# A change to a kernel

A Trainium2 kernel in raw Bass. Each change is traced through the code before it is run; then its result is given, and at the end why.

## The inputs

From the reference program:

~~~python
kernel_name = 'mk_decoder_postln_d2_seqx_r4_0d7c41'
~~~

The reference program's inputs, by name, type and shape:

~~~text
x: float32 [4, 512, 256]
ctx_1024: float32 [4, 1601, 256]
mask_BxS2_bk0: bool [4, 1601]
L0_attn_Wqkv: float32 [256, 768]
L0_attn_bqkv: float32 [768]
L0_attn_Wout: float32 [256, 256]
L0_attn_bout: float32 [256]
L0_attn_omega: float32 [2, 16, 16, 32]
L0_attn_quad_nodes: float32 [2]
L0_attn_quad_weights: float32 [2]
L0_xattn_W: float32 [256, 512]
L0_xattn_b: float32 [256]
L0_ffn_Wr: float32 [256, 8]
L0_ffn_br: float32 [8]
L0_ffn_ln_g: float32 [256]
L0_ffn_ln_b: float32 [256]
L0_ffn_W1: float32 [8, 256, 1024]
L0_ffn_b1: float32 [8, 1024]
L0_ffn_W2: float32 [8, 1024, 256]
L0_ffn_b2: float32 [8, 256]
L1_attn_in_proj_weight: float32 [3072, 256]
L1_attn_in_proj_bias: float32 [3072]
L1_attn_out_proj_weight: float32 [256, 1024]
L1_attn_out_proj_bias: float32 [256]
L1_xattn_kv_gate: float32 []
L1_xattn_gamma_media: float32 [256]
L1_xattn_beta_media: float32 [256]
L1_xattn_gamma_lat: float32 [256]
L1_xattn_beta_lat: float32 [256]
L1_xattn_Wq: float32 [256, 512]
L1_xattn_Wk: float32 [256, 512]
L1_xattn_Wv: float32 [256, 512]
L1_xattn_Wout: float32 [512, 256]
L1_ffn_gate_w: float32 [256, 8]
L1_ffn_w1: float32 [8, 256, 1024]
L1_ffn_b1: float32 [8, 1024]
L1_ffn_w2: float32 [8, 1024, 256]
L1_ffn_b2: float32 [8, 256]
~~~

## The kernel

This version passes the check below. Parts that the changes do not touch are left out, as marked.

~~~python
from contextlib import ExitStack
import numpy as np
import concourse.bass as bass
from concourse import mybir
F32 = mybir.dt.float32
F32R = mybir.dt.float32r
I32 = mybir.dt.int32
U32 = mybir.dt.uint32
U8 = mybir.dt.uint8
ALU = mybir.AluOpType
ACT = mybir.ActivationFunctionType
AX_X = mybir.AxisListType.X
P = 128
B, S, D = 4, 512, 256
KD = D // P
J = S // P
T = B * J
LN_EPS = 1e-5
E, F = 8, 1024
# ... lines 20 to 25 left out
def layer0_attention(nc, sc, g):
    ctx = ExitStack()
    numbers = g["a_sems"] = []
    with ctx:
        def sb(name, shape, dt=F32):
            return ctx.enter_context(nc.sbuf_tensor("a_" + name, shape, dt))
        def sem(name):
            s = ctx.enter_context(nc.semaphore("a_" + name))
            numbers.append(s.num)
            return s
# ... lines 36 to 77 left out
        mv = sb("mv", [P, 4, 2])
        ve = sb("ve", [P, 4])
        rs = sb("rs", [P, 4])
# ... lines 81 to 110 left out
        def uses(g_, place):
            b, s = g_ // J + 1, g_ % J
            made = []
# ... lines 114 to 197 left out
        def _(pool):
            n = [0]
            def link(ins):
                n[0] += 1
                ins.then_inc(pchain, 1)
                pool.wait_ge(pchain, n[0])
# ... lines 204 to 208 left out
            nc.gpsimd.tensor_scalar(fscale[:, 3:4], nodes[:, 0:1], 0.0, 2.0, ALU.max, ALU.mult).then_inc(consts, 1)
            nc.gpsimd.tensor_scalar(fscale[:, 1:2], nodes[:, 0:1], -1.0, None, ALU.mult).then_inc(consts, 1)
            nc.gpsimd.tensor_scalar(fscale[:, 2:3], nodes[:, 1:2], 0.0, 1.0 / M0, ALU.max, ALU.mult).then_inc(consts, 1)
            pool.wait_ge(consts, 5)
            nc.gpsimd.tensor_tensor(fscale[:, 0:1], fscale[:, 3:4], g["half"][:], ALU.pow).then_inc(consts, 1)
            def square(t):
# ... lines 215 to 217 left out
                nc.gpsimd.tensor_tensor(sq[:, t % 2, :], qk[:, t % J, :], qk[:, t % J, :], ALU.mult).then_inc(squared, 1)
            def scale(t):
# ... lines 220 to 223 left out
            def residual_input(b):
# ... lines 225 to 227 left out
                nc.gpsimd.tensor_tensor(x, x, bout[:, None, :].to_broadcast([P, J, D]), ALU.add).then_inc(xres_ready, 1)
            def rstd(i, t, mv_ready, ready):
                at = 2 * i + t % 2
                pool.wait_ge(mv_ready, t + 1)
                link(nc.gpsimd.tensor_scalar(ve[:, at:at + 1], mv[:, at, 1:2], LN_EPS, None, ALU.add))
                nc.gpsimd.tensor_tensor(rs[:, at:at + 1], ve[:, at:at + 1], g["mhalf"][:], ALU.pow).then_inc(ready, 1)
# ... lines 234 to 258 left out
        def _(act):
# ... lines 260 to 292 left out
            def turned(dst):
                turns[0] += 1
                act.wait_ge(turn_done, turns[0])
                nc.scalar.copy(dst[:], PS[:, TURN, 0:D].rearrange("p (k n) -> p k n", k=KD)).then_inc(turn_moved, 1)
# ... lines 297 to 315 left out
        def _(dve):
            n = [0]
            wides, outs = [0], [0]
            def token(ins):
                n[0] += 1
                ins.then_inc(chain, 1)
                return n[0]
            def link(ins):
                dve.wait_ge(chain, token(ins))
            def mean(b, k):
# ... lines 326 to 329 left out
                nc.vector.reduce_sum(csum[:, k:k + 1], ctxT[:], AX_X).then_inc(mean_ready, 1)
# ... lines 331 to 359 left out
            def clip(use):
# ... lines 361 to 370 left out
                nc.vector.tensor_scalar(dst, dst, fscale[:, 2:3], None, ALU.mult).then_inc(q_ready, 1)
# ... lines 372 to 405 left out
            def statistics(i, t, r, ready):
                at = 2 * i + t % 2
                link(nc.vector.bn_stats(bn[:, at, :], r))
                nc.vector.bn_aggr(mv[:, at, :], bn[:, at, :]).then_inc(ready, 1)
            def first_residual(t):
# ... lines 411 to 416 left out
                nc.vector.tensor_tensor(r, PS[:, OUT, 0:D], X[:, t, :], ALU.add).then_inc(out_read, 1)
                dve.wait_ge(out_read, outs[0])
                statistics(0, t, r, mv1_ready)
            def second_residual(t):
# ... lines 421 to 426 left out
                nc.vector.tensor_tensor(r, PS[:, OUT, 0:D], x1pb[:, t % 2, :], ALU.add).then_inc(out_read, 1)
                dve.wait_ge(out_read, outs[0])
                statistics(1, t, r, mv2_ready)
            def first_norm(t):
# ... lines 431 to 435 left out
                nc.vector.tensor_scalar(x1[:, t % 2, :], r1[:, t % 2, :], mv[:, at, 0:1], rs[:, at:at + 1],
                                        ALU.subtract, ALU.mult).then_inc(x1_ready, 1)
            def second_norm(t):
                dve.wait_ge(rs2_ready, t + 1)
                at = 2 + t % 2
                nc.vector.tensor_scalar(X[:, t, :], r2[:, t % 2, :], mv[:, at, 0:1], rs[:, at:at + 1],
                                        ALU.subtract, ALU.mult).then_inc(x2_ready, 1)
            def logits(t):
                outs[0] += 1
                dve.wait_ge(out_done, outs[0])
                nc.vector.tensor_tensor(LG[:, t, :], PS[:, OUT, 0:E], brt[:], ALU.add).then_inc(out_read, 1)
            def context(b):
                outs[0] += 1
                dve.wait_ge(out_done, outs[0])
                nc.vector.tensor_tensor(pb[:, b % 2, :], PS[:, OUT, 0:D], bx[:], ALU.add).then_inc(out_read, 1)
# ... lines 451 to 497 left out
        def _(pe):
            turns, wides, outs = [0], [0], [0]
            def fill(use):
# ... lines 501 to 515 left out
                elif kind == "f":
# ... lines 517 to 520 left out
                    half, at = p // 4, slice(64 * (p % 4 // 2), 64 * (p % 4 // 2) + 64)
# ... lines 522 to 531 left out
            def scores(t, k):
                b, first, pair = t // J, t % J // 2 * 2, 4 * (t % 2)
# ... lines 534 to 551 left out
            def weigh(t):
                b, first, pair = t // J, t % J // 2 * 2, 4 * (t % 2)
                later = first > 0
                if t >= 1:
                    pe.wait_ge(av_moved, t)
                if later:
                    pe.wait_ge(wide_read, WIDE_USE["S", b] + 1)
                pe.wait_ge(zeroed, 3)
                pe.wait_ge(masked, 2 * ROUNDS * (t + 1))
                for h in range(2):
                    def out(i, c):
                        return PS[32 * i:32 * i + HW0, AV, 2 * P * h + c:2 * P * (h + 1)]
                    for i in range(4):
                        nc.tensor.matmul(out(i, 0), v1[:, b % 2, first, 2 * (pair + i) + h, :], even[:, h, i, :],
                                         start=True, stop=False)
                    if later:
                        for i in range(4):
                            nc.tensor.matmul(out(i, 0), state[:, pair + i, h, :],
                                             qfT[:, b % 2, pair + i, first * P:(first + 2) * P], start=False, stop=False)
                    for i in range(4):
                        mm = nc.tensor.matmul(out(i, P), v1[:, b % 2, first + 1, 2 * (pair + i) + h, :], odd[:, h, i, :],
                                              start=False, stop=True)
                mm.then_inc(av_done, 1)
# ... lines 575 to 667 left out
        def sb(name, shape, dt=F32):
            return ctx.enter_context(nc.sbuf_tensor("f%d_%s" % (layer, name), shape, dt))
        def sem(name):
            return ctx.enter_context(nc.semaphore("f%d_%s" % (layer, name)))
# ... lines 672 to 688 left out
def dispatch(nc, g, layer, slot, tile_expert, gates, load_expert, b1, b2, b_loaded):
# ... lines 690 to 695 left out
    with ctx:
        def sb(name, shape, dt=F32):
            return ctx.enter_context(nc.sbuf_tensor("d%d_%s" % (layer, name), shape, dt))
        def sem(name):
            return ctx.enter_context(nc.semaphore("d%d_%s" % (layer, name)))
        before = sb("before", [P, P])
# ... lines 702 to 720 left out
        at = sb("at", [P, TC, E])
# ... lines 722 to 727 left out
        stats_ready, rs_ready, xn_done, xn_ready = sem("stats_ready"), sem("rs_ready"), sem("xn_done"), sem("xn_ready")
        if layer == 0:
# ... lines 730 to 733 left out
            mv = sb("mv", [P, T, 2])
            rs = sb("rs", [P, T])
# ... lines 736 to 747 left out
        def _(pool):
# ... lines 749 to 759 left out
            if layer == 0:
                pool.wait_ge(stats_ready, T)
                nc.gpsimd.tensor_scalar(rs[:], mv[:, :, 1], LN_EPS, None, ALU.add).then_inc(rs_ready, 1)
                pool.wait_ge(rs_ready, 1)
                nc.gpsimd.tensor_tensor(rs[:], rs[:], g["mhalf"][:].to_broadcast([P, T]), ALU.pow).then_inc(rs_ready, 1)
# ... lines 765 to 775 left out
        def _(act):
            act.wait_ge(ex_in, 1)
            if C == 1:
                nc.scalar.activation(ex[:], ex[:], ACT.Exp).then_inc(ex_done, 1)
            else:
                nc.scalar.activation(gd[:], gd[:], ACT.Exp).then_inc(ex_done, 1)
        @block.vector
        def _(dve):
            n = [0]
            def link(ins):
                n[0] += 1
                ins.then_inc(chain, 1)
                dve.wait_ge(chain, n[0])
            dve.wait_ge(consts, 6)
            link(nc.vector.tensor_scalar(less[:], iotaf[:, 0:E], -100.0, None, ALU.add))
            for c in range(C):
                src = LG if c == 0 else lg2
                link(nc.vector.reduce_max(top[:, c, :], src[:], AX_X))
                link(nc.vector.tensor_tensor(eq[:], src[:], top[:, c, :, None].to_broadcast([P, T, E]), ALU.is_equal))
                link(nc.vector.tensor_scalar(cand[:], eq[:], -100.0, None, ALU.mult))
                link(nc.vector.tensor_tensor(cand[:], cand[:], iotaf[:, None, 0:E].to_broadcast([P, T, E]), ALU.add))
                link(nc.vector.tensor_reduce(low[:], cand[:], AX_X, ALU.min))
                ins = nc.vector.tensor_tensor(oh[:, :, c, :], less[:, None, :].to_broadcast([P, T, E]),
                                              low[:, :, None].to_broadcast([P, T, E]), ALU.is_equal)
                if c < C - 1:
                    link(ins)
                    link(nc.vector.tensor_scalar(lg2[:], oh[:, :, c, :], -1e30, None, ALU.mult))
                    link(nc.vector.tensor_tensor(lg2[:], lg2[:], LG[:], ALU.add))
                else:
                    ins.then_inc(oh_ready, 1)
            if C == 1:
                nc.vector.tensor_tensor(ex[:], LG[:], top[:, 0, :, None].to_broadcast([P, T, E]),
# ... lines 808 to 810 left out
            if layer == 0:
                for t in range(T):
                    nc.vector.bn_stats(bn[:, t, :], X[:, t, :]).then_inc(bchain, 1)
                for t in range(T):
                    dve.wait_ge(bchain, t + 1)
                    nc.vector.bn_aggr(mv[:, t, :], bn[:, t, :]).then_inc(stats_ready, 1)
            dve.wait_ge(ex_done, 1)
            if C == 1:
                link(nc.vector.reduce_sum(gd[:], ex[:], AX_X))
                link(nc.vector.reciprocal(gates[:, :, 0], gd[:]))
            else:
                link(nc.vector.tensor_scalar(low[:], gd[:], 1.0, None, ALU.add))
                link(nc.vector.reciprocal(gates[:, :, 0], low[:]))
                link(nc.vector.tensor_tensor(gates[:, :, 1], gates[:, :, 0], gd[:], ALU.mult))
# ... lines 825 to 828 left out
            link(nc.vector.tensor_tensor_scan(flat(cum), flat(again), flat(tot), 0.0, ALU.mult, ALU.add))
            link(nc.vector.tensor_scalar(slotf[:, 0:T], iotaf[:, 0:T], float(P), None, ALU.mult))
            link(nc.vector.tensor_tensor(more[:], cum[:, :, TC - 1:TC].to_broadcast([P, E, T]),
                                         slotf[:, None, 0:T].to_broadcast([P, E, T]), ALU.is_gt))
            link(nc.vector.reduce_sum(ntile[:], more[:], AX_X))
            link(nc.vector.tensor_tensor_scan(tend[:], ones[:, 0:E], ntile[:], 0.0, ALU.mult, ALU.add))
            link(nc.vector.tensor_tensor(row0[:], tend[:], ntile[:], ALU.subtract))
            link(nc.vector.tensor_scalar(row0[:], row0[:], float(P), None, ALU.mult))
            link(nc.vector.tensor_tensor(base[:], cum[:], tot[:], ALU.subtract))
            link(nc.vector.tensor_tensor(base[:], base[:], row0[:, :, None].to_broadcast([P, E, TC]), ALU.add))
            link(nc.vector.tensor_tensor(at[:], PS[:, 0, 0:TC * E].rearrange("p (n e) -> p n e", e=E),
                                         base[:].rearrange("p e n -> p n e"), ALU.add))
            link(nc.vector.tensor_tensor(at[:], at[:], oh[:].rearrange("p t c e -> p (t c) e"), ALU.mult))
            link(nc.vector.reduce_sum(slotf[:], at[:], AX_X))
            nc.vector.tensor_copy(slot[:], slotf[:]).then_inc(slot_ready, 1)
            if layer == 0:
                dve.wait_ge(rs_ready, 2)
                dve.wait_ge(ln_loaded, 32)
                for t in range(T):
                    link(nc.vector.tensor_scalar(xn[:, t, :], X[:, t, :], mv[:, t, 0:1], rs[:, t:t + 1],
                                                 ALU.subtract, ALU.mult))
                    link(nc.vector.tensor_tensor(xn[:, t, :], xn[:, t, :], lng[:], ALU.mult))
                    nc.vector.tensor_tensor(xn[:, t, :], xn[:, t, :], lnb[:], ALU.add).then_inc(xn_ready, 1)
            link(nc.vector.tensor_tensor(past[:], iotaf[:, :, None].to_broadcast([P, NT + 2, E]),
                                         tend[:, None, :].to_broadcast([P, NT + 2, E]), ALU.is_ge))
            link(nc.vector.reduce_sum(tef[:], past[:], AX_X))
# ... lines 855 to 863 left out
def multiply(nc, g, layer, w1, w2, b1, b2, tile_expert, load_expert, w_loaded, b_loaded):
# ... lines 865 to 871 left out
    with ctx:
        def sb(name, shape, dt=F32):
            return ctx.enter_context(nc.sbuf_tensor("m%d_%s" % (layer, name), shape, dt))
        def sem(name):
            return ctx.enter_context(nc.semaphore("m%d_%s" % (layer, name)))
        own = sb("own", [P, KD * F])
# ... lines 878 to 883 left out
        own_ready = sem("own_ready")
# ... lines 885 to 916 left out
        def _(pe):
# ... lines 918 to 924 left out
            def hidden(i):
                pe.wait_ge(own_ready, i + 1)
# ... lines 927 to 929 left out
                for c in range(KF):
                    for k in range(KD):
                        mm = nc.tensor.matmul(PS[:, HB + 2 * (i % 2) + c // 4, (c % 4) * P:(c % 4 + 1) * P],
                                              own[:, k * F + c * P:k * F + (c + 1) * P], xT[:, i % 2, k, :],
# ... lines 934 to 957 left out
        def activate(eng, i, e):
# ... lines 959 to 961 left out
            for c in range(KF):
                src = PS[:, HB + 2 * (i % 2) + c // 4, (c % 4) * P:(c % 4 + 1) * P]
                bias = b1[:, bass.ds(e * KF + c, 1)]
                if layer == 0:
                    ins = nc.vector.tensor_scalar(hT[:, i % 2, c, :], src, bias, 0.0, ALU.add, ALU.max)
# ... lines 967 to 970 left out
        def _(act):
            def turned(i):
                act.wait_ge(xT_done, i + 1)
                if i >= 2:
                    act.wait_ge(h_done, i - 1)
                nc.scalar.copy(xT[:, i % 2], PS[:, XB + i % 2, 0:D].rearrange("p (k n) -> p k n", k=KD)).then_inc(xT_ready, 1)
            act.wait_ge(b_loaded, 32)
            turned(0)
            turned(1)
            for i in range(NT):
                if i + 2 < NT:
                    turned(i + 2)
# ... lines 983 to 985 left out
        def _(dve):
            def fetch(i):
# ... lines 988 to 992 left out
                nc.vector.tensor_copy(own[:], w1[:, bass.ds(e * (KD * F), KD * F)]).then_inc(own_ready, 1)
            dve.wait_ge(b_loaded, 32)
            fetch(0)
            for i in range(NT + 1):
# ... lines 997 to 1000 left out
                if i >= 1:
# ... lines 1002 to 1005 left out
                    nc.vector.tensor_tensor(y[:, (i - 1) % 2, :], PS[:, YB + (i - 1) % 2, 0:D], b2[:, bass.ds(e * D, D)], ALU.add)\
                        .then_inc(y_ready, 1)
def collect(nc, g, layer, slot, gates, room):
# ... lines 1009 to 1013 left out
    with ctx:
        def sb(name, shape, dt=F32):
            return ctx.enter_context(nc.sbuf_tensor("c%d_%s" % (layer, name), shape, dt))
        def sem(name):
            return ctx.enter_context(nc.semaphore("c%d_%s" % (layer, name)))
        yg = room[:, 0:T * C * D].rearrange("p (t c d) -> p t c d", t=T, c=C)
        bn, mv, ve, rs = sb("bn", [P, T, 6]), sb("mv", [P, T, 2]), sb("ve", [P, T]), sb("rs", [P, T])
        gathered = [sem("gathered%d" % i) for i in range(T // GROUP)]
        chain, stats_ready, rs_ready = sem("chain"), sem("stats_ready"), sem("rs_ready")
# ... lines 1023 to 1026 left out
        def _(sp):
            if layer == 1:
                for q in range(T // GROUP):
                    sp.wait_ge(x_ready, q + 1)
                    at = slice(q * GROUP, (q + 1) * GROUP)
# ... lines 1032 to 1034 left out
        def _(pool):
            for q in range(T // GROUP + LAG):
# ... lines 1037 to 1041 left out
                if q >= LAG:
                    at = slice((q - LAG) * GROUP, (q - LAG + 1) * GROUP)
                    pool.wait_ge(stats_ready, q - LAG + 1)
                    nc.gpsimd.tensor_scalar(ve[:, at], mv[:, at, 1], LN_EPS, None, ALU.add).then_inc(ve_ready, 1)
                    pool.wait_ge(ve_ready, q - LAG + 1)
                    nc.gpsimd.tensor_tensor(rs[:, at], ve[:, at], g["mhalf"][:].to_broadcast([P, GROUP]), ALU.pow)\
                        .then_inc(rs_ready, 1)
        @block.vector
        def _(dve):
            n = [0]
            def link(ins):
                n[0] += 1
                ins.then_inc(chain, 1)
                dve.wait_ge(chain, n[0])
            for q in range(T // GROUP + LAG):
                if q < T // GROUP:
                    dve.wait_ge(gathered[q], 16 * GROUP * C)
                    tiles = range(q * GROUP, (q + 1) * GROUP)
                    for c in range(C):
                        for t in tiles:
                            ins = nc.vector.scalar_tensor_tensor(X[:, t, :], yg[:, t, c, :], gates[:, t, c:c + 1],
                                                                 X[:, t, :], ALU.mult, ALU.add)
# ... lines 1064 to 1067 left out
                    for t in tiles:
                        ins = nc.vector.bn_aggr(mv[:, t, :], bn[:, t, :])
                    ins.then_inc(stats_ready, 1)
                if q >= LAG:
                    dve.wait_ge(rs_ready, q - LAG + 1)
                    for t in range((q - LAG) * GROUP, (q - LAG + 1) * GROUP):
                        ins = nc.vector.tensor_scalar(X[:, t, :], X[:, t, :], mv[:, t, 0:1], rs[:, t:t + 1],
                                                      ALU.subtract, ALU.mult)
# ... lines 1076 to 1078 left out
H1, HD1 = 16, 64
P1 = H1 * HD1
NB1 = 3 * P1 + D
BF16 = mybir.dt.bfloat16
def layer1_weights(nc, ctx, g):
    w = g["l1_w"] = ctx.enter_context(nc.sbuf_tensor("l1_w", [P, KD, 3 * P1], F32))
# ... lines 1085 to 1089 left out
    def prepare(pool, chain):
        whole = w[0:1].rearrange("p k n -> p (k n)")[:, 0:NB1]
        first = w[0:1].rearrange("p k n -> p (k n)")[:, NB1:NB1 + NB1 // 2].bitcast(BF16)
        n = [0]
        def link(ins):
            n[0] += 1
            ins.then_inc(chain, 1)
            pool.wait_ge(chain, n[0])
        pool.dma_start(whole, g["L1_attn_b"][0:1, :]).then_inc(b_loaded, 16)
        pool.wait_ge(g["consts"], g["n_consts"])
        link(nc.gpsimd.tensor_copy(ones3[:], g["ones"][0:3, :]))
        pool.wait_ge(b_loaded, 16)
        for i in range(3):
            if i >= 1:
                pool.wait_ge(sent, 16 * i)
            link(nc.gpsimd.tensor_copy(first, whole))
            pool.dma_start(bias[i:i + 1, :], first).then_inc(sent, 16)
            if i < 2:
                link(nc.gpsimd.tensor_tensor(whole, whole, first, ALU.subtract))
        pool.wait_ge(sent, 48)
        for k in range(KD):
            for part in range(3):
                at = slice(part * P1, (part + 1) * P1)
                pool.dma_start(w[:, k, at], g["L1_attn_w"][:, k, at]).then_inc(loaded, 16)
        g["l1_loads"] = 3 * KD
    g["l1_prepare"] = prepare
def layer1_attention(nc, top, g):
    ctx = ExitStack()
    with ctx:
        def sb(name, shape, dt=F32):
            return ctx.enter_context(nc.sbuf_tensor("l1_" + name, shape, dt))
        def sem(name):
            return ctx.enter_context(nc.semaphore("l1_" + name))
        PS, X, ident = g["PS"], g["X"], g["ident"]
        w, w_loaded = g["l1_w"], g["l1_loaded"]
        wo = sb("wo", [P, KF, D])
        wo_loaded = sem("wo_loaded")
        RING, PB, OB = 4, 4, 6
        bias, ones3, bias_sent = g["l1_bias"], g["l1_ones3"], g["l1_bias_sent"]
# ... lines 1129 to 1137 stand in the diff
        r = sb("r", [P, B, D])
        bn, mv, ve, rs = sb("bn", [P, B, 6]), sb("mv", [P, B, 2]), sb("ve", [P, B]), sb("rs", [P, B])
# ... lines 1140 to 1146 stand in the diff
        TURNED = B // 2
        CHUNKS = [(s, n) for s in range(B) for n in range(4)] + [(s, n) for s in range(B) for n in (4, 5)]
        USES = TURNED + len(CHUNKS)
        QK = TURNED + 4 * B
        PAIRS = sorted(((s, t) for s in range(B) for t in range(B)), key=max)
        POOL_PAIRS = (2, 5, 8, 11, 14)
        NP = len(POOL_PAIRS)
        def tile(s, grp):
            return X[:, s * J + grp, :]
        def heads(grp, s, part):
# ... lines 1157 to 1169 stand in the diff
            g["clear"](sp, 1)
        @block.gpsimd
        def _(pool):
            for grp in range(J):
# ... lines 1174 to 1188 stand in the diff
            def move(grp, u):
                n = grp * USES + u
                act.wait_ge(ring_done, n + 1)
                if u < TURNED:
                    dst = xT[:, 2 * u:2 * u + 2].rearrange("p s k n -> p (s k n)")
                else:
                    s, m = CHUNKS[u - TURNED]
                    dst = qkv[:, grp % 2, s, m * 512:(m + 1) * 512]
                    if grp >= 2 and u == TURNED:
                        act.wait_ge(o_ready, (grp - 1) * B)
# ... lines 1199 to 1215 stand in the diff
                n = grp * B + s
                act.wait_ge(oT_done, n + 1)
                if n >= 2:
                    act.wait_ge(proj_done, n - 1)
                nc.scalar.copy(oT[:, s % 2].rearrange("p c n -> p (c n)"),
# ... lines 1221 to 1241 stand in the diff
            def token(ins):
                n[0] += 1
                ins.then_inc(chain, 1)
                return n[0]
# ... lines 1246 to 1261 stand in the diff
                s, t = PAIRS[i]
# ... lines 1263 to 1274 stand in the diff
                    if i < B * B and i not in POOL_PAIRS:
                        if own(i) >= 2:
# ... lines 1277 to 1317 stand in the diff
            def fill(grp, u):
                n = grp * USES + u
                if n >= RING:
                    pe.wait_ge(ring_free, n - RING + 1)
                bank = PS[:, n % RING, :]
                if u < TURNED:
                    for i in range(2):
                        for k in range(KD):
                            mm = nc.tensor.transpose(bank[:, (i * KD + k) * P:(i * KD + k + 1) * P],
                                                     tile(2 * u + i, grp)[:, k * P:(k + 1) * P], ident[:])
                else:
                    s, m = CHUNKS[u - TURNED]
                    if u == TURNED:
                        pe.wait_ge(ring_free, grp * USES + TURNED)
                    at = slice(m * 512, (m + 1) * 512)
                    nc.tensor.matmul(bank, ones3[:], bias[:, at], start=True, stop=False)
                    for k in range(KD):
                        mm = nc.tensor.matmul(bank, xT[:, s, k, :], w[:, k, at], start=False, stop=(k == KD - 1))
                mm.then_inc(ring_done, 1)
            def turn_out(grp, s):
                n = grp * B + s
                pe.wait_ge(o_ready, n + 1)
                if n >= 1:
                    pe.wait_ge(oT_ready, n)
                for c in range(KF):
                    mm = nc.tensor.transpose(PS[:, OB + c // 4, (c % 4) * P:(c % 4 + 1) * P],
                                             o[:, s, c * P:(c + 1) * P], ident[:])
                mm.then_inc(oT_done, 1)
            def project(grp, s):
                pe.wait_ge(oT_ready, grp * B + s + 1)
# ... lines 1348 to 1352 left out
                nc.tensor.matmul(out, ones3[:], bias[:, 3 * P1:NB1], start=True, stop=False)
                for c in range(KF):
                    mm = nc.tensor.matmul(out, oT[:, s % 2, c, :], wo[:, c, :], start=False, stop=(c == KF - 1))
                mm.then_inc(proj_done, 1)
            pe.wait_ge(w_loaded, 16 * g["l1_loads"])
            pe.wait_ge(bias_sent, 48)
            for u in range(USES):
                fill(0, u)
            for grp in range(J):
                if grp + 1 < J:
                    for u in range(USES):
# ... lines 1364 to 1372 left out
def layer1_cross(nc, top, g):
# ... lines 1374 to 1386 left out
    NPC = len(PIECES)
# ... lines 1388 to 1392 left out
    with ctx:
        def sb(name, shape, dt=F32):
            return ctx.enter_context(nc.sbuf_tensor("x_" + name, shape, dt))
        def sem(name):
            return ctx.enter_context(nc.semaphore("x_" + name))
# ... lines 1398 to 1406 left out
        NS = CT + J
        bn, mv, ve, rs = sb("bn", [P, NS, 6]), sb("mv", [P, NS, 2]), sb("ve", [P, NS]), sb("rs", [P, NS])
# ... lines 1409 to 1426 left out
        stats_ready, eps_added, rs_ready, ln_ready = sem("stats_ready"), sem("eps_added"), sem("rs_ready"), sem("ln_ready")
# ... lines 1428 to 1432 left out
        summed, av_done, o_ready = sem("summed"), sem("av_done"), sem("o_ready")
# ... lines 1434 to 1444 left out
        def uses(s, gi):
            made = []
            if s == -1:
                if gi == 0:
                    for i in range(len(CGROUPS)):
                        made += turns(0, i)
                    made += [("q", 0, 0)] + [("K", 0, 0, c) for c in range(NG)]
                return made
            b, i = s // UB, s % UB
            p = i // 2
            if exists(s):
                if i % 2 == 0:
                    made += [("K", b, p, NG - 1)] if gi == 0 and s > 0 else []
                    made.append(("V", b, p, gi))
                else:
                    nb, np_ = (b, p + 1) if p + 1 < PAIRS_X else (b + 1, 0)
                    if nb < B:
                        made.append(("K", nb, np_, gi - 1) if gi >= 1 else ("q", nb, np_))
                at = (i - TURN_SLOT) * NG + gi
                if b + 1 < B and 0 <= at < KD * len(CGROUPS):
                    made.append(("N", b + 1) + divmod(at, KD))
            if b >= 1:
                if i == 2 and gi in (2, 4):
                    made.append(("O", b - 1, gi // 2 - 1))
                if i in (4, 5) and gi in (1, 3):
                    made.append(("x" if gi == 1 else "L", b - 1, i - 4))
            return made
# ... lines 1472 to 1500 left out
        def key_cols(c):
            return slice(EDGES[c] * P, EDGES[c + 1] * P)
        def piece_of(t):
            return next(k for k, (lo, hi) in enumerate(PIECES) if lo <= t < hi)
        def scores_at(u, t):
            k = piece_of(t)
            first = 2 * ((u * NPC + k) % 2)
            at = t - PIECES[k][0]
            return first, slice(at * QN, (at + 1) * QN)
# ... lines 1510 to 1533 left out
        def _(pool):
            def rstd(b):
                pool.wait_ge(stats_ready, b + 1)
                nc.gpsimd.tensor_scalar(ve[:], mv[:, :, 1], LN_EPS, None, ALU.add).then_inc(eps_added, 1)
                pool.wait_ge(eps_added, b + 1)
                nc.gpsimd.tensor_tensor(rs[:], ve[:], g["mhalf"][:].to_broadcast([P, NS]), ALU.pow).then_inc(rs_ready, 1)
            def rstd_out(b):
                pool.wait_ge(mv2_ready, J * (b + 1))
                nc.gpsimd.tensor_scalar(ve2[:], mv2[:, :, 1], LN_EPS, None, ALU.add).then_inc(eps2_added, 1)
                pool.wait_ge(eps2_added, b + 1)
                nc.gpsimd.tensor_tensor(rs2[:], ve2[:], g["mhalf"][:].to_broadcast([P, J]), ALU.pow).then_inc(rs2_ready, 1)
            nc.gpsimd.memset(mv[:, CT - 1, :], 1.0).then_inc(consts, 1)
            nc.gpsimd.memset(kvT[:, :, :, KEYS:KT * P], 0.0).then_inc(consts, 1)
            def add_up(u, k):
# ... lines 1548 to 1551 left out
                if k < 7:
                    first = tile[:, 0:2, :] if k == 0 else total2[:]
                    ins = nc.gpsimd.tensor_tensor(total2[:], first, tile[:, 2 * k + 2:2 * k + 4, :], ALU.add)
                elif k == 7:
                    if u >= 1:
                        pool.wait_ge(av_done, u * NG)
                    ins = nc.gpsimd.tensor_tensor(total[:], total2[:, 0, :], total2[:, 1, :], ALU.add)
                else:
                    ins = nc.gpsimd.tensor_tensor(total[:], total[:], tile[:, KT - 1, :], ALU.add)
                ins.then_inc(summed, 1)
            rstd(0)
            for s in SLOTS:
                b, i = s // UB, s % UB
                for gi in range(NG):
                    if s >= 0 and i == 3 and gi == 0 and b + 1 < B:
                        rstd(b + 1)
                    if s >= 0 and i == 3 and gi == 0 and b >= 1:
                        rstd_out(b - 1)
                    for u, ks_ in ((s - 2, {0: (4, 5), 1: (6, 7, 8)}), (s - 1, {1: (0,), 2: (1, 2), 3: (3,)})):
                        if exists(u) and u < UNITS - 1:
                            for k in ks_.get(gi, ()):
                                add_up(u, k)
        @block.scalar
        def _(act):
            def move(use):
                act.wait_ge(ring_done, USE[use] + 1)
                src = bank(use)
                if use[0] == "N":
# ... lines 1580 to 1586 left out
                    ins = nc.scalar.activation(dst, src[:, 0:wd], ACT.Identity, bias=cols[:, at + KD + k:at + KD + k + 1],
                                               scale=cols[:, at + k:at + k + 1])
# ... lines 1589 to 1597 left out
                else:
                    _, b, half = use
                    if (b, half) > (0, 0):
                        act.wait_ge(ring_done, USE[("L", b - 1, 1) if half == 0 else ("L", b, 0)] + 1)
                    ins = nc.scalar.copy(x5T[:].rearrange("p j k n -> p (j k n)"), src)
                ins.then_inc(moved, 1)
            def exponent(u, c):
                act.wait_ge(lowered, u * NPC + LOWERED[c])
                p_ = pt[:, u % 2, EDGES[c]:EDGES[c + 1], :]
                nc.scalar.activation(p_, p_, ACT.Exp).then_inc(exp_done, 1)
            act.wait_ge(w_loaded, 16 * 6)
            act.wait_ge(mask_ready, 1)
            for s in SLOTS:
                for gi in range(NG):
# ... lines 1612 to 1618 left out
                    if exists(s):
                        b = s // UB
                        for t in TILES[gi]:
# ... lines 1622 to 1625 left out
                            first, half = scores_at(s, t)
                            nc.scalar.activation(pt[:, s % 2, t, :].rearrange("p (h n) -> p h n", h=2),
                                                 PS[:, first:first + 2, half], ACT.Identity,
# ... lines 1629 to 1632 left out
        def _(dve):
            n = [0]
            def token(ins):
                n[0] += 1
                ins.then_inc(chain, 1)
                return n[0]
            def link(ins):
                dve.wait_ge(chain, token(ins))
            def stats(b, i):
# ... lines 1642 to 1644 left out
                return token(nc.vector.bn_stats(bn[0:np_, i, :], src))
            def aggregate(b, i, after):
                _, _, np_ = source(b, i)
                dve.wait_ge(chain, after)
                ins = nc.vector.bn_aggr(mv[0:np_, i, :], bn[0:np_, i, :])
                if i == NS - 1:
                    ins.then_inc(stats_ready, 1)
            def normalise(b, i):
                src, dst, np_ = source(b, i)
                if i == 0:
                    dve.wait_ge(rs_ready, b + 1)
                nc.vector.tensor_scalar(dst, src, mv[0:np_, i, 0:1], rs[0:np_, i:i + 1], ALU.subtract, ALU.mult)\
                    .then_inc(ln_ready, 1)
            def gate(b):
                dve.wait_ge(moved, MOVED[last_turn(b)])
                for k in range(KD):
                    ins = nc.vector.tensor_scalar(kvT[:, b % 2, k, S2:KEYS], latT[:, k, :], cols[:, 4 * KD:4 * KD + 1], None, ALU.mult)
                ins.then_inc(gated, 1)
            def taken(use):
                src = bank(use)
                dve.wait_ge(ring_done, USE[use] + 1)
                if use[0] == "O":
                    _, b, half = use
                    for i in range(2):
                        j = 2 * half + i
                        x = X[:, b * J + j, :]
                        ins = nc.vector.tensor_tensor(x, src[:, i * D:(i + 1) * D], x, ALU.add)
                        if i == 0:
                            first = token(ins)
                    ins.then_inc(read, 1)
                    for i in range(2):
                        j = 2 * half + i
                        if i == 0:
                            dve.wait_ge(chain, first)
# ... lines 1679 to 1682 left out
                else:
                    first = use[1] * J + 2 * use[2]
# ... lines 1685 to 1702 left out
            def high(u):
                dve.wait_ge(t_done, u + 1)
                nc.vector.reduce_max(nm[:, u % 2, :], PS[:, MB, :].rearrange("p (j n) -> p j n", n=P), AX_X).then_inc(nm_ready, 1)
# ... lines 1706 to 1712 left out
            def weighted(u):
# ... lines 1714 to 1718 left out
                nc.vector.tensor_tensor(o[:, p, hq * QN:(hq + 1) * QN], PS[:, AVB, 0:QN], rb[:], ALU.mult).then_inc(o_ready, 1)
            dve.wait_ge(mask_loaded, 16)
            nc.vector.tensor_scalar(maskf[:], mask8[:], -1e30, None, ALU.mult).then_inc(mask_ready, 1)
# ... lines 1722 to 1770 left out
        def _(pe):
            def fill(use):
# ... lines 1773 to 1807 left out
                elif kind == "O":
                    _, b, half = use
                    pe.wait_ge(o_ready, (b + 1) * UB)
# ... lines 1811 to 1815 left out
                elif kind == "x":
                    _, b, half = use
                    pe.wait_ge(x5_ready, b * J + 2 * half + 2)
# ... lines 1819 to 1831 left out
            for s in SLOTS:
                for gi in range(NG):
                    def weigh(u):
                        b, p, hq = unit(u)
                        pe.wait_ge(exp_done, u * NG + gi + 1)
                        if gi == 0 and u >= 1:
                            pe.wait_ge(o_ready, u)
                        released(pe, ("V", b, p, gi))
                        for t in TILES[gi]:
                            for h in range(2):
                                mm = nc.tensor.matmul(PS[h * HDX:(h + 1) * HDX, AVB, 0:QN],
                                                      vs[:, p % 2, t, h * HDX:(h + 1) * HDX],
                                                      pt[:, u % 2, t, h * QN:(h + 1) * QN],
                                                      start=(t == 0), stop=False)
                        if u == UNITS - 1:
                            for t in TILES[gi]:
                                for h in range(2):
                                    mm = nc.tensor.matmul(PS[h * HDX:(h + 1) * HDX, AVB, QN:2 * QN], ones[:, 0:HDX],
                                                          pt[:, u % 2, t, h * QN:(h + 1) * QN], start=False, stop=(t == KT - 1))
                        elif gi == NG - 1:
                            pe.wait_ge(summed, (u + 1) * SUMS)
                            for h in range(2):
                                mm = nc.tensor.matmul(PS[h * HDX:(h + 1) * HDX, AVB, QN:2 * QN], ones[:, 0:HDX],
                                                      total[:, h * QN:(h + 1) * QN], start=False, stop=True)
                        mm.then_inc(av_done, 1)
                    def scores():
# ... lines 1858 to 1860 left out
                        for t in TILES[gi]:
# ... lines 1862 to 1865 left out
                            first, half = scores_at(s, t)
# ... lines 1867 to 1872 left out
                    def turned(u):
                        pe.wait_ge(s_most, u * KT + KT)
                        if u >= 1:
                            pe.wait_ge(lowered, u * NPC)
                        for j in range(SPAN // P):
                            mm = nc.tensor.transpose(PS[:, MB, j * P:(j + 1) * P], most[:, j * P:(j + 1) * P], ident[:])
                        mm.then_inc(t_done, 1)
# ... lines 1880 to 1933 left out
def constants(nc, ctx, g):
    sb = lambda name, shape, dt=F32: ctx.enter_context(nc.sbuf_tensor(name, shape, dt))
# ... lines 1936 to 1940 left out
    g["half"] = sb("half", [P, 1])
    g["mhalf"] = sb("mhalf", [P, 1])
# ... lines 1943 to 1947 left out
    def clear(eng, layer):
        n = tiles_of(layer + 1) + 2
        eng.wait_ge(g["consts"], g["n_consts"])
        eng.dma_start(g["xs%d" % layer].rearrange("(n p) d -> p n d", p=P),
                      zeros[:, None, :].to_broadcast([P, n, D])).then_inc(g["xs_cleared"], 16)
# ... lines 1953 to 1957 left out
    with nc.Block() as block:
        @block.gpsimd
        def _(pool):
            pool.memset(g["ident"][:], 0.0).then_inc(g["consts"], 1)
            pool.memset(g["ones"][:], 1.0).then_inc(g["consts"], 1)
            pool.memset(g["half"][:], 0.5).then_inc(g["consts"], 1)
            pool.memset(g["mhalf"][:], -0.5).then_inc(g["consts"], 1)
# ... lines 1965 to 2028 left out
~~~

## The check

Each version is built for the chip and then run in the instruction-level simulator with its race detector on. The run must end, and the outputs must be finite and agree with the reference within bounds. A version can fail by a data race, a semaphore race, a deadlock, NaN or inf, wrong values, a read of memory that it has not written, or a refusal by the build. The simulator fills memory that was never written with NaN and refuses most reads of bytes that still belong to an earlier tile.

## Change 1, to the kernel above

~~~diff
--- before.py
+++ after.py
@@ -1129,9 +1129,9 @@
         xT = sb("xT", [P, B, KD, P])
         qkv = sb("qkv", [P, 2, B, 3 * P1])
         prod = sb("prod", [P, 2, P1])
-        pp = sb("pp", [P, 1, P1])
+        pp = sb("pp", [P, P1])
         wp = sb("wp", [P, 2, P1])
-        sc = sb("sc", [P, B, B, H1])
+        sc = sb("sc", [P, 2, B, B, H1])
         mx = sb("mx", [P, B, H1])
         o = sb("o", [P, B, P1])
         oT = sb("oT", [P, 2, KF, P])
@@ -1140,7 +1140,7 @@
         chain = sem("chain")
         ring_done, ring_free = sem("ring_done"), sem("ring_free")
         pp_ready, pp_used, sc_ready, ex_ready, attn_ready = sem("pp_ready"), sem("pp_used"), sem("sc_ready"), sem("ex_ready"), sem("attn_ready")
-        wp_ready, third_added, o_ready = sem("wp_ready"), sem("third_added"), sem("o_ready")
+        own_ready, wp_ready, third_added, o_ready = sem("own_ready"), sem("wp_ready"), sem("third_added"), sem("o_ready")
         oT_done, oT_ready, proj_done = sem("oT_done"), sem("oT_ready"), sem("proj_done")
         r_ready, mv_ready, rs_ready, x_ready = sem("r_ready"), sem("mv_ready"), sem("rs_ready"), sem("x_ready")
         block = ctx.enter_context(nc.Block())
@@ -1157,13 +1157,15 @@
             return qkv[:, grp % 2, s, part * P1:(part + 1) * P1].rearrange("p (h d) -> p h d", d=HD1)
         def by_head(a):
             return a.rearrange("p (h d) -> p h d", d=HD1)
-        def share(s, t):
-            return sc[:, s, t, :, None].to_broadcast([P, H1, HD1])
+        def share(grp, s, t):
+            return sc[:, grp % 2, s, t, :, None].to_broadcast([P, H1, HD1])
         def rstd(pool, grp):
-            pool.wait_ge(mv_ready, (grp + 1) * B)
-            nc.gpsimd.tensor_scalar(ve[:], mv[:, :, 1], LN_EPS, None, ALU.add).then_inc(rs_ready, 1)
-            pool.wait_ge(rs_ready, 2 * grp + 1)
-            nc.gpsimd.tensor_tensor(rs[:], ve[:], g["mhalf"][:].to_broadcast([P, B]), ALU.pow).then_inc(rs_ready, 1)
+            for half in range(2):
+                n, at = 2 * grp + half, slice(2 * half, 2 * half + 2)
+                pool.wait_ge(mv_ready, 2 * n + 2)
+                nc.gpsimd.tensor_scalar(ve[:, at], mv[:, at, 1], LN_EPS, None, ALU.add).then_inc(rs_ready, 1)
+                pool.wait_ge(rs_ready, 2 * n + 1)
+                nc.gpsimd.tensor_tensor(rs[:, at], ve[:, at], g["mhalf"][:].to_broadcast([P, 2]), ALU.pow).then_inc(rs_ready, 1)
         @block.sync
         def _(sp):
             sp.dma_start(wo[:], g["L1_attn_wo"]).then_inc(wo_loaded, 16)
@@ -1174,15 +1176,12 @@
                 for k, i in enumerate(POOL_PAIRS):
                     s, t = PAIRS[i]
                     pool.wait_ge(ring_free, grp * USES + TURNED + 4 * (max(s, t) + 1))
-                    if k == 0:
-                        if grp >= 1:
-                            pool.wait_ge(pp_used, grp * NP)
-                    else:
+                    if grp * NP + k >= 1:
                         pool.wait_ge(pp_used, grp * NP + k)
-                    nc.gpsimd.tensor_tensor(by_head(pp[:, 0, :]), heads(grp, s, 0), heads(grp, t, 1), ALU.mult)\
-                        .then_inc(pp_ready, 1)
-                if grp >= 1:
-                    rstd(pool, grp - 1)
+                    nc.gpsimd.tensor_tensor(by_head(pp[:]), heads(grp, s, 0), heads(grp, t, 1), ALU.mult).then_inc(pp_ready, 1)
+                    if k == 0 and grp >= 2:
+                        rstd(pool, grp - 2)
+            rstd(pool, J - 2)
             rstd(pool, J - 1)
         @block.scalar
         def _(act):
@@ -1199,17 +1198,15 @@
                 nc.scalar.copy(dst, PS[:, n % RING, :]).then_inc(ring_free, 1)
             def weigh(grp, part):
                 s, t, q = part // 8, 2 + part // 4 % 2, part % 4
-                if q == 0:
-                    if part == 0:
-                        act.wait_ge(attn_ready, grp + 1)
-                        if grp >= 1:
-                            act.wait_ge(o_ready, grp * B)
-                    if s >= 1:
-                        act.wait_ge(third_added if t == 2 else o_ready, grp * B + s)
+                if part == 0:
+                    act.wait_ge(attn_ready, grp + 1)
+                    act.wait_ge(ring_free, (grp + 1) * USES)
+                if q == 0 and grp + s >= 1:
+                    act.wait_ge(third_added if t == 2 else o_ready, grp * B + s)
                 for h in range(4 * q, 4 * q + 4):
                     ins = nc.scalar.activation(wp[:, t % 2, h * HD1:(h + 1) * HD1],
                                                qkv[:, grp % 2, t, 2 * P1 + h * HD1:2 * P1 + (h + 1) * HD1],
-                                               ACT.Copy, scale=sc[:, s, t, h:h + 1])
+                                               ACT.Copy, scale=sc[:, grp % 2, s, t, h:h + 1])
                 if q == 3:
                     ins.then_inc(wp_ready, 1)
             def turned(grp, s):
@@ -1221,21 +1218,29 @@
                                PS[:, OB:OB + 2, :].rearrange("p b n -> p (b n)")).then_inc(oT_ready, 1)
             for u in range(USES):
                 move(0, u)
-            EXP_AT = (3, 9, 9, 3)
             for grp in range(J):
                 made = 0
-                for u in range(USES):
-                    if grp + 1 < J:
+                for s in range(B + 1):
+                    if grp >= 1 and s < B:
+                        turned(grp - 1, s)
+                    if s == 0:
+                        act.wait_ge(sc_ready, grp + 1)
+                        nc.scalar.activation(sc[:, grp % 2], sc[:, grp % 2], ACT.Exp, scale=HD1 ** -0.5).then_inc(ex_ready, 1)
+                    if grp >= 1 and 2 <= s < B:
+                        for part in range(made, made + 4):
+                            weigh(grp, part)
+                        made += 4
+                if grp + 1 < J:
+                    for u in range(USES):
                         move(grp + 1, u)
-                    if u == EXP_AT[grp]:
-                        act.wait_ge(sc_ready, grp + 1)
-                        nc.scalar.activation(sc[:], sc[:], ACT.Exp, scale=HD1 ** -0.5).then_inc(ex_ready, 1)
-                    if u > EXP_AT[grp]:
-                        while made < 32 and made < 32 * (u - EXP_AT[grp]) / (USES - 1 - EXP_AT[grp]):
-                            weigh(grp, made)
-                            made += 1
-                for s in range(B):
-                    turned(grp, s)
+                        for part in range(made, min(made + 2, 32)):
+                            weigh(grp, part)
+                        made = min(made + 2, 32)
+            for s in range(B):
+                while made < min(32, 8 * s + 16):
+                    weigh(J - 1, made)
+                    made += 1
+                turned(J - 1, s)
         @block.vector
         def _(dve):
             n = [0]
@@ -1246,16 +1251,15 @@
             def link(ins):
                 dve.wait_ge(chain, token(ins))
             def residual(grp, s):
-                if s == 0:
-                    dve.wait_ge(proj_done, (grp + 1) * B)
+                dve.wait_ge(proj_done, grp * B + s // 2 * 2 + 2)
                 nc.vector.tensor_tensor(r[:, s, :], PS[:, PB + s // 2, (s % 2) * D:(s % 2 + 1) * D], tile(s, grp), ALU.add)\
                     .then_inc(r_ready, 1)
                 dve.wait_ge(r_ready, grp * B + s + 1)
                 link(nc.vector.bn_stats(bn[:, s, :], r[:, s, :]))
                 nc.vector.bn_aggr(mv[:, s, :], bn[:, s, :]).then_inc(mv_ready, 1)
-            def norm(grp):
-                dve.wait_ge(rs_ready, 2 * grp + 2)
-                for s in range(B):
+            def norm(grp, half):
+                dve.wait_ge(rs_ready, 4 * grp + 2 * half + 2)
+                for s in (2 * half, 2 * half + 1):
                     nc.vector.tensor_scalar(tile(s, grp), r[:, s, :], mv[:, s, 0:1], rs[:, s:s + 1],
                                             ALU.subtract, ALU.mult).then_inc(x_ready, 1)
             def score(grp, i, product):
@@ -1263,12 +1267,24 @@
                 if i in POOL_PAIRS:
                     k = POOL_PAIRS.index(i)
                     dve.wait_ge(pp_ready, grp * NP + k + 1)
-                    nc.vector.reduce_sum(sc[:, s, t, :], by_head(pp[:, 0, :]), AX_X).then_inc(pp_used, 1)
+                    nc.vector.reduce_sum(sc[:, grp % 2, s, t, :], by_head(pp[:]), AX_X).then_inc(pp_used, 1)
                 else:
                     dve.wait_ge(chain, product)
-                    token(nc.vector.reduce_sum(sc[:, s, t, :], by_head(prod[:, own(i) % 2, :]), AX_X))
+                    token(nc.vector.reduce_sum(sc[:, grp % 2, s, t, :], by_head(prod[:, own(i) % 2, :]), AX_X))
             def own(i):
                 return i - sum(p < i for p in POOL_PAIRS)
+            def first_two(grp, s):
+                if grp >= 1:
+                    dve.wait_ge(oT_done, (grp - 1) * B + s + 1)
+                link(nc.vector.tensor_tensor(by_head(o[:, s, :]), heads(grp, 0, 2), share(grp, s, 0), ALU.mult))
+                link(nc.vector.tensor_tensor(by_head(prod[:, s % 2, :]), heads(grp, 1, 2), share(grp, s, 1), ALU.mult))
+                nc.vector.tensor_tensor(o[:, s, :], o[:, s, :], prod[:, s % 2, :], ALU.add).then_inc(own_ready, 1)
+            def add(grp, s, t):
+                m = grp * B + s
+                dve.wait_ge(wp_ready, 2 * m + t - 1)
+                dve.wait_ge(own_ready if t == 2 else third_added, m + 1)
+                nc.vector.tensor_tensor(o[:, s, :], o[:, s, :], wp[:, t % 2, :], ALU.add)\
+                    .then_inc(third_added if t == 2 else o_ready, 1)
             for grp in range(J):
                 product = {}
                 for i in range(B * B + 1):
@@ -1277,41 +1293,49 @@
                             dve.wait_ge(chain, n[0])
                         s, t = PAIRS[i]
                         dve.wait_ge(ring_free, grp * USES + TURNED + 4 * (max(s, t) + 1))
+                        if grp >= 1 and own(i) < 2:
+                            dve.wait_ge(own_ready, grp * B)
                         product[i] = token(nc.vector.tensor_tensor(
                             by_head(prod[:, own(i) % 2, :]), heads(grp, s, 0), heads(grp, t, 1), ALU.mult))
                     if i >= 1:
                         score(grp, i - 1, product.get(i - 1))
-                    if grp >= 1 and i in (4, 5, 6, 7):
-                        residual(grp - 1, i - 4)
-                if grp >= 1:
-                    norm(grp - 1)
+                    if grp >= 1 and i >= 2 and i % 2 == 0:
+                        add(grp - 1, (i - 2) // 4, 2 + (i - 2) // 2 % 2)
+                    if grp >= 2 and i in (5, 9):
+                        norm(grp - 2, i // 8)
                 dve.wait_ge(chain, n[0])
                 dve.wait_ge(pp_used, (grp + 1) * NP)
-                link(nc.vector.reduce_max(mx[:], sc[:].rearrange("p s t h -> p s h t"), AX_X))
-                nc.vector.tensor_tensor(sc[:], sc[:], mx[:, :, None, :].to_broadcast([P, B, B, H1]),
+                now = sc[:, grp % 2]
+                link(nc.vector.reduce_max(mx[:], now.rearrange("p s t h -> p s h t"), AX_X))
+                nc.vector.tensor_tensor(now, now, mx[:, :, None, :].to_broadcast([P, B, B, H1]),
                                         ALU.subtract).then_inc(sc_ready, 1)
                 dve.wait_ge(ex_ready, grp + 1)
-                link(nc.vector.reduce_sum(mx[:], sc[:].rearrange("p s t h -> p s h t"), AX_X))
+                link(nc.vector.reduce_sum(mx[:], now.rearrange("p s t h -> p s h t"), AX_X))
                 link(nc.vector.reciprocal(mx[:], mx[:]))
-                nc.vector.tensor_tensor(sc[:], sc[:], mx[:, :, None, :].to_broadcast([P, B, B, H1]), ALU.mult)\
+                nc.vector.tensor_tensor(now, now, mx[:, :, None, :].to_broadcast([P, B, B, H1]), ALU.mult)\
                     .then_inc(attn_ready, 1)
                 dve.wait_ge(attn_ready, grp + 1)
                 dve.wait_ge(ring_free, (grp + 1) * USES)
                 for s in range(B):
-                    at = grp * 2 * B + 2 * s
-                    if grp >= 1:
-                        dve.wait_ge(oT_done, (grp - 1) * B + s + 1)
-                    first = token(nc.vector.tensor_tensor(by_head(o[:, s, :]), heads(grp, 0, 2), share(s, 0), ALU.mult))
-                    link(nc.vector.tensor_tensor(by_head(prod[:, 0, :]), heads(grp, 1, 2), share(s, 1), ALU.mult))
-                    link(nc.vector.tensor_tensor(o[:, s, :], o[:, s, :], prod[:, 0, :], ALU.add))
-                    dve.wait_ge(wp_ready, at + 1)
-                    nc.vector.tensor_tensor(o[:, s, :], o[:, s, :], wp[:, 0, :], ALU.add).then_inc(third_added, 1)
-                    dve.wait_ge(third_added, grp * B + s + 1)
-                    dve.wait_ge(wp_ready, at + 2)
-                    nc.vector.tensor_tensor(o[:, s, :], o[:, s, :], wp[:, 1, :], ALU.add).then_inc(o_ready, 1)
-            for s in range(B):
-                residual(J - 1, s)
-            norm(J - 1)
+                    first_two(grp, s)
+                    if grp == J - 1 and s >= 2:
+                        add(grp, s - 2, 2)
+                        add(grp, s - 2, 3)
+                if grp >= 1:
+                    for s in range(B):
+                        residual(grp - 1, s)
+            last = J - 1
+            add(last, 2, 2)
+            add(last, 2, 3)
+            norm(last - 1, 0)
+            norm(last - 1, 1)
+            add(last, 3, 2)
+            add(last, 3, 3)
+            for half in range(2):
+                for s in (2 * half, 2 * half + 1):
+                    residual(last, s)
+            for half in range(2):
+                norm(last, half)
             dve.wait_ge(x_ready, J * B)
         @block.tensor
         def _(pe):
~~~

### Trace

1. The diff, hunk by hunk.
 - Hunk 1: `pp` becomes [P, P1]; `sc` gains a leading 2, indexed by `grp % 2`.
 - Hunk 2: new semaphore `own_ready`.
 - Hunk 3: `share` takes `grp`; `rstd` works on two halves of `ve`, `rs`, `mv`, with new counts on `mv_ready` and `rs_ready`.
 - Hunk 4: the Pool loop waits on `pp_used`, and runs `rstd(grp - 2)` after k = 0; `rstd(J-2)` and `rstd(J-1)` come last.
 - Hunk 5: `weigh` has new waits on `ring_free`, `third_added`, `o_ready`, and a doubled `sc`.
 - Hunk 6: the ACT order is new: turns of grp-1, exp, some weights, then each `move(grp + 1, u)` followed by two weigh parts.
 - Hunk 7: `residual` waits by pairs on `proj_done`; `norm` takes a half.
 - Hunk 8: `score` uses the new `sc` and `pp`; `first_two` and `add` are new.
 - Hunk 9: DVE puts `add(grp - 1, ...)` inside the next group's score loop, and the tail is new.

2. Sizes. `pp` keeps 4096 bytes per partition. `sc` goes from 4·4·16·4 = 1024 bytes to 2048. Growth is 1 KiB; the total cannot be formed. `sc[:, grp % 2, s, t, h:h+1]` is a [P, 1] scale, and `now.rearrange("p s t h -> p s h t")` has the same four dims as before. The operands are legal.

3. Does `rstd` by halves count right? With n = 2·grp + half, the add is increment 2n+1 and the pow 2n+2. For grp = 0, half = 0 the wait is `rs_ready` 1, and `norm(0, 0)` waits 2; for half = 1 they are 3 and 4. `norm(3, 1)` waits 12+2+2 = 16, which is 2·7+2. `mv_ready` 2n+2 covers the two `bn_aggr` of the half. The halves use disjoint columns of `ve` and `rs`. `norm(grp - 2)` is issued before `residual(grp - 1)` on DVE, DVE waits on its own later increments between them, and Pool rewrites `rs` only after the `mv_ready` of that residual, so `r`, `mv` and `rs` are read before their next writers. This closes.

4. `residual` reads bank `PB + s // 2`. For s = 0 it now waits for `proj_done` grp·4+2, so both writers of bank 4 are finished while PE may be in bank 5. The wait that guards the next group's projection lies in left-out lines, so that part stays open.

5. `first_two`, grp = 0. s = 0 writes `o[:, 0]` with a link, writes `prod[:, 0]` with a link, then adds and raises `own_ready` to 1. s = 1 uses `prod[:, 1]`. At s = 2, `prod[:, 0]` is rewritten after the s = 0 add has read it; that is the same in-order engine, and s = 1's links lie between. In the next group the first two products wait for `own_ready` at grp·4. `add(0, 0, 2)` waits `own_ready` 1 and `wp_ready` 2·0+2-1 = 1; `add(0, 0, 3)` waits `third_added` 1 and `wp_ready` 2. The pairing of t with counts is right.

6. `weigh` and the two slots of `wp`. Parts 0–3 are s = 0, t = 2, slot 0; parts 4–7 are s = 0, t = 3, slot 1; part 8 is s = 1, t = 2, slot 0 again. The line `if q == 0 and grp + s >= 1:` makes part 8 of group 0 wait for `third_added` at 0·4+1 = 1, which is the completion of `add(0, 0, 2)`. The data is protected. The remaining question is who can reach that increment, and when.

7. The ACT queue for grp = 0, by hand. `move(0, u)` for all u leaves `ring_free` at USES. TURNED = 4 // 2 = 2, CHUNKS has 16 + 8 = 24 entries, so USES = 26 and `ring_free` = 26. ACT waits `sc_ready` 1 and does the exp. With grp = 0 there are no turns and no weights in the `s` loop, so `made` = 0. Then:
 - `move(1, 0)`: ring_free 27, parts 0, 1.
 - `move(1, 1)`: 28, parts 2, 3.
 - `move(1, 2)`: 29, parts 4, 5.
 - `move(1, 3)`: 30, parts 6, 7.
 - `move(1, 4)`: 31, parts 8, 9.
 Part 0 waits `attn_ready` 1 and `ring_free` 26, both reachable: DVE finishes group 0's scores from the moves already made. Part 4 has q = 0 but grp + s = 0, so it has no wait. Part 8 waits for `third_added` 1 before `move(1, 5)` is issued.

8. The DVE queue at the same point. In group 0 there is no `add`, because `if grp >= 1 and i >= 2 and i % 2 == 0` is false. After `attn_ready`, DVE waits `ring_free` 26, runs `first_two(0, 0..3)`, and skips both the last-group adds and the residuals. It enters grp = 1, i = 0. `PAIRS[0]` is (0, 0), and 0 is not in `POOL_PAIRS`, so the product branch runs: `dve.wait_ge(ring_free, grp * USES + TURNED + 4 * (max(s, t) + 1))` = 26 + 2 + 4 = 32. The first `add(0, 0, 2)` is only at i = 2, behind this wait.

9. Does anything else break the circle? `ring_free` is raised only by the copy in `move`, on ACT, and stands at 31. `third_added` is raised only by `add` on DVE, and stands at 0. ACT's sixth move, which would give 32, is behind part 8 in the same instruction stream. PE does not matter here: `fill(1, 5)` is use 31 and needs `ring_free` 28, so it can fill its bank, but only ACT empties it. Pool's first pair in group 1 is `PAIRS[2]`, which waits for `ring_free` of at least 32 as well. The Trainium skill describes one instruction stream per engine, synchronised only by semaphores, so a wait blocks everything behind it on that engine. ACT waits on DVE and DVE on ACT, one move short, on every schedule.

10. The remaining places, briefly. `move(2, TURNED)` waits `o_ready` 4, from adds spread over DVE's group 1, and would raise similar ordering questions, but execution never gets there. Group 0's accesses before the stop look ordered: exp after `sc_ready`, weights after `attn_ready`, `move(1, u)` from u = TURNED on into the other half of `qkv`.

11. Weighing. The certain fault is the cycle between part 8 (`third_added` ≥ 1) and DVE's product (0, 0) of group 1 (`ring_free` ≥ 32 against 31). No race or bad value was found ahead of it, and the unseen PE lines cannot supply either increment. The forecast is a deadlock early in layer 1 attention, at the change from group 0 to group 1.

Verdict before the run: it deadlocks (chance of passing: 3 in 100).

### Result

The version deadlocked.

~~~text
DeadlockException: Deadlock detected!
simulate(): machine quiescent with 52 timeline(s) still parked — deadlock:
  core 0 I-10094: parked on SemWait { wait: SyncWait { sync_type: semaphore, id: 190, ant_name: Some("l1_ring_free"), wait_mode: sem_ge_imm, wait_value: Some(32), wait_reg: None }, receive_overhead_ns: 11 }
  core 0 I-10763: parked on SemWait { wait: SyncWait { sync_type: semaphore, id: 190, ant_name: Some("l1_ring_free"), wait_mode: sem_ge_imm, wait_value: Some(32), wait_reg: None }, receive_overhead_ns: 29 }
  core 0 I-11388: parked on SemWait { wait: SyncWait { sync_type: semaphore, id: 97, ant_name: Some("barrier_Pool_Activation_PE_DVE_SP_release"), wait_mode: sem_ge_imm, wait_value: Some(1), wait_reg: None }, receive_overhead_ns: 0 }
[cut]
~~~

## Trying a fix

Step 9 found it: both printed waits on `l1_ring_free` (the message is cut) want 32, one move beyond part 8's wait for `third_added`. Parts 12, 16, 20, 24 and 28 share the slip, and groups 1 and 2 reach part 8 after one move. Each part needs its move count first.

~~~diff
--- before.py
+++ after.py
@@ -1234,7 +1234,8 @@
                     for u in range(USES):
                         move(grp + 1, u)
-                        for part in range(made, min(made + 2, 32)):
+                        cap = 8 if u < TURNED + 7 else 12 if u < TURNED + 11 else 24 if u < TURNED + 15 else 32
+                        for part in range(made, min(made + 2, cap)):
                             weigh(grp, part)
-                        made = min(made + 2, 32)
+                        made = min(made + 2, cap)
             for s in range(B):
                 while made < min(32, 8 * s + 16):
~~~

Part 8 now follows 10 moves, parts 12 to 23 follow 14, and parts 24 to 31 follow 18. These are the moves that DVE needs before the matching `add` at i = 2, 4, 6, 8, 10 and 12. At two parts per move, 32 is reached by u = 22 from either start, 0 or 8. No count or allocation changes. A race or a left-out PE wait hidden by the first stop remains the main risk. Chance of passing: 82 in 100.

The patched version passed the check.

The run confirms that the capped `weigh` order ends and passes; the patched version was not run on a chip. The patch cures the circle, since each awaited add now has its moves ahead of it. The 18 moves named for parts 24 to 31 are where their cap lifts: at two parts per move from u = 13, part 24 comes after 20 moves, which is more than the 18 that DVE needs. It gives up the overlap of later parts with early moves, a small piece of the change. DVE is another place: adds of `grp - 1` could stand ahead of its product at i = 0. The first two alone would not do: in group 0, part 16 comes after nine moves and waits for `third_added` 2, from the add at i = 6, which stands behind the product (0, 1) that needs ten. The caps were tested only together.

## Why change 1 failed

The rule comes from the code and the Trainium skill's architecture page: each engine has its own instruction stream and they meet only through semaphores, so a wait that cannot be met stops everything behind it.

Before the change the same ACT wait was safe, because DVE made both adds for each s inside that group's own loop, before it turned to the next group's products and their waits for moves.

A chip would hang too (not run): the skill's hang page lists unsatisfiable semaphore waits as a cause.

The trace in hindsight. Steps 7 to 9 decided it, and they hold. Recounted: USES 26, part 8 after `move(1, 4)`, use 31 needing `ring_free` 28, and 2·7+2 = 16 all hold. Step 9 gives Pool's wait only as at least 32: `PAIRS[2]` is (1, 0), so it is 26 + 2 + 8 = 36, and the second printed wait on 32 is therefore likely PE's fill of use 35 (35 - 4 + 1 = 32). Step 4 left the bank's next writer open because its lines are left out; the patched version does not touch those lines and passed, so the simulator had no objection there. Step 10 doubted the wrong wait: `o_ready` 4 would be met, because DVE makes all of group 0's adds before it raises `attn_ready` to 2, which ACT awaits before any `move(2, u)`.

To carry over. When work is deferred into the next loop trip of one engine, list which semaphore it raises and check that no other engine waits for that increment before issuing the step the deferred work's own queue is waiting on; count both values at the trip boundary.
